# A change to a kernel

A Trainium2 kernel in raw Bass. Each change is traced through the code before it is run; then its result is given, and at the end why.

## The inputs

The reference program's inputs, by name, type and shape:

~~~text
L0_attn_x: float32 [4, 512, 128]
L0_attn_W_state: float32 [128, 128]
L0_attn_b_state: float32 [128]
L0_attn_W_gate: float32 [128, 128]
L0_attn_b_gate: float32 [128]
L0_ffn_ln1_w: float32 [128]
L0_ffn_ln1_b: float32 [128]
L0_ffn_in_proj_w: float32 [384, 128]
L0_ffn_in_proj_b: float32 [384]
L0_ffn_out_proj_w: float32 [128, 128]
L0_ffn_out_proj_b: float32 [128]
L0_ffn_ln2_w: float32 [128]
L0_ffn_ln2_b: float32 [128]
L0_ffn_router_w: float32 [8, 128]
L0_ffn_w1: float32 [8, 128, 256]
L0_ffn_w2: float32 [8, 256, 128]
L1_attn_w_qkv: float32 [128, 3072]
L1_attn_b_qkv: float32 [3072]
L1_attn_w_out: float32 [1024, 128]
L1_attn_b_out: float32 [128]
L1_ffn_Wp1: float32 [128, 128]
L1_ffn_bp1: float32 [128]
L1_ffn_Wp2: float32 [128, 8]
L1_ffn_bp2: float32 [8]
L1_ffn_W1: float32 [8, 128, 256]
L1_ffn_b1: float32 [8, 256]
L1_ffn_W2: float32 [8, 256, 128]
L1_ffn_b2: float32 [8, 128]
L1_ffn_Wo: float32 [128, 128]
L1_ffn_bo: float32 [128]
~~~

## The kernel

This version passes the check below. Parts that the changes do not touch are left out, as marked.

~~~python
from contextlib import ExitStack
import numpy as np
import concourse.bass as bass
from concourse import mybir
ALU = mybir.AluOpType
ACT = mybir.ActivationFunctionType
F32 = mybir.dt.float32
F32R = mybir.dt.float32r
I32 = mybir.dt.int32
X = mybir.AxisListType.X
P = 128
B, T, D = 4, 512, 128
CH = T // P
BD = B * D
H0, HD0 = 16, 8
E = 8
F = 256
FT = F // P
H1, HD1 = 16, 64
PAIRS = H1 // 2
UNIT = 256
UNITS = B * T // UNIT
TB = P // H1
KB = UNIT // TB
MB = KB // 4
VECTOR_SPREADS = (4, 6)
OB = MB // 2
EPS = 1e-5
NEG = -3.0e38
MASKED = -1.0e30
XNT_STEP = (0, 19, 28, 37)
PX_STEP = (0, 27, 35, 46)
ATT_EXP_STEP = (53, 69, 88, 105)
ATTT_STEP = (98, 120, 143, 168)
H2T_STEP = (134, 151, 174, 194)
ROUTER_EXP_STEP = 204
MOE_STEP = 207
MOE_PERIOD = 9
GATE_TANH_STEP = [MOE_STEP + MOE_PERIOD * c + 1 for c in range(CH)]
MOE_LAG = 20
FREE_US = 0.3
COPY_BANKS = 2
COPIES = ([(kind, c) for c in range(CH) for kind in ("xnT", "px")]
          + [("attT", 0), ("attT", 1), ("h2T", 0), ("attT", 2), ("h2T", 1), ("attT", 3), ("h2T", 2), ("h2T", 3)])
COPY_AT = {use: n for n, use in enumerate(COPIES)}
MISC_BANKS = 4
MISC = ([("bias", 0, 0)] + [("qkv", 0, b) for b in range(B)] + [("qkv", 1, b) for b in range(B)]
# ... lines 48 to 50 left out
MISC_AT = {use: n for n, use in enumerate(MISC)}
def build(nc, ins, out):
    with ExitStack() as ctx:
        def sb(name, *shape, dt=F32):
            return ctx.enter_context(nc.sbuf_tensor(name, list(shape), dt))
        def sem(name):
            return ctx.enter_context(nc.semaphore(name))
        bank = [ctx.enter_context(nc.psum_tensor(f"bank{i}", [P, 512], F32)) for i in range(8)]
        first = ExitStack()
        def first_sb(name, *shape):
            return first.enter_context(nc.sbuf_tensor(name, list(shape), F32))
# ... lines 62 to 94 left out
        def over(tensor, shape, first=0):
            flat = tensor[:]
            while len(flat.shape) > 2:
                free = "abcd"[:len(flat.shape) - 1]
                flat = flat.rearrange(f"p {' '.join(free)} -> p {' '.join(free[:-2])} ({free[-2]} {free[-1]})")
            names = "abcd"[:len(shape)]
            flat = flat[:, first:first + int(np.prod(shape))]
            return flat.rearrange(f"p ({' '.join(names)}) -> p {' '.join(names)}", **dict(zip(names, shape)))
# ... lines 103 to 115 left out
        heads_words = sb("heads_words", P, CH * B * 3 * D + CH * 10 * D)
# ... lines 117 to 208 left out
        xc = sb("xc", P, UNIT)
        posb = sb("posb", P, PAIRS, P)
        vt = over(xn_tok, (2, H1 * HD1))
        vb = over(w2, (KB, HD1))
        sc1 = over(heads_words, (KB, H1), CH * B * 3 * D + UNIT * H1)
        m1 = over(heads_words, (3, KB), CH * B * 3 * D + UNIT * H1 + KB * H1)
        pex = over(w1, (4, 4, P)).rearrange("p r k (t g) -> p r k t g", t=TB)
        ptT = over(heads_words, (2, 4, P))
        onT = over(z_tok, (UNIT, PAIRS))
        v_dram = nc.dram_tensor("v_by_token", (2, P, H1 * HD1), F32, kind="Internal").ap()
        S, TR, O, PR = bank[0:2], bank[2:4], [bank[4], bank[7]], bank[5:7]
        FB = [bank[2], bank[3], bank[4], bank[7]]
        YB = [bank[0], bank[1], bank[7], bank[4]]
        QB = [bank[5], bank[2], bank[4], bank[5]]
        KB4 = [bank[6], bank[3], bank[7], bank[6]]
        VB = [bank[0], bank[1], bank[6], bank[5]]
        w_split = sem("w_qkv_split")
        halves_ready = sem("unit_split")
        empty_unit = sem("empty_unit_ready")
        masks_in = sem("masks_loaded")
        xc_ready = sem("unit_staged")
        posb_ready = sem("positions_ready")
        q_ready = sem("q_projected")
        q_free = sem("q_copied")
        k_ready = sem("k_projected")
# ... lines 234 to 241 left out
        sc_max = sem("block_scores_ready")
        sc_sub = sem("unit_scores_centred")
        sc_exp = sem("unit_exp_ready")
        prob = sem("unit_probs_ready")
        small = sem("softmax_step")
        small_split = sem("split_step")
        spread_v = sem("vector_spread_probs")
        spread_p = sem("gpsimd_spread_probs")
        turned = sem("probs_turned")
# ... lines 251 to 258 left out
        def tile_of(t, n):
            return t[:].rearrange("p c b d -> p (c b) d")[:, bass.ds(n, 1), :].rearrange("p a d -> p (a d)")
        def wait_spread(engine, u, m):
            if m in VECTOR_SPREADS:
                engine.wait_ge(spread_v, len(VECTOR_SPREADS) * u + VECTOR_SPREADS.index(m) + 1)
            else:
                others = [n for n in range(MB) if n not in VECTOR_SPREADS]
                engine.wait_ge(spread_p, len(others) * u + others.index(m) + 1)
        def copy_of(n, half, h):
            src = O[n % 2][half * HD1:(half + 1) * HD1, :].rearrange("p (k t q h) -> p k t q h", k=4, t=TB, h=2)
            dst = onT[h * HD1:(h + 1) * HD1, n * 64:(n + 1) * 64, :].rearrange("p (k j t) q -> p k j (t q)", k=4, j=2)
            return dst[:, :, half, :], src[:, :, :, :, h].rearrange("p k t q -> p k (t q)")
        block = ctx.enter_context(nc.Block())
        def misc_bank(use):
            return bank[3 + MISC_AT[use] % MISC_BANKS]
        def turn_bank(c):
            return bank[7] if c < CH - 1 else bank[1]
        def copy_bank(use):
            return bank[1 + COPY_AT[use] % COPY_BANKS]
        @block.sync
        def _(sp):
# ... lines 280 to 297 left out
            for dst, name in ((qT, "mask_q"), (kT, "mask_k")):
                sp.dma_start(dst[HD1:P].rearrange("p (k t) h -> p k (t h)", t=TB),
                             ins[name].unsqueeze(1).broadcast_to(wide)).then_inc(masks_in, 16)
            sp.wait_ge(empty_unit, 1)
            sp.wait_ge(xn2T_done, 1)
            sp.dma_start(xc[:], xn2T[:, 0, :]).then_inc(xc_ready, 16)
            def v_store():
                sp.dma_start(v_dram.rearrange("b p n -> p b n"), vt[:]).then_inc(v_out, 16)
            def v_load():
                sp.dma_start(vb[:], v_dram.rearrange("b (k t) (g d) -> (t g) (b k) d", t=TB, d=HD1)
                             ).then_inc(v_in, 16)
            def y_store(u):
                sp.dma_start(out[bass.ds(u, 1), :, :, :].rearrange("u b p d -> p (u b) d"),
                             s_all[:].rearrange("p c b d -> p (c b) d")[:, bass.ds(2 * u, 2), :]).then_inc(d_out, 16)
# ... lines 312 to 323 left out
            with sp.Fori(0, UNITS - 1) as u:
# ... lines 325 to 330 left out
                sp.wait_ge(v_out, u * 16 + 32)
                sp.wait_ge(pvd, u * MB + MB + 2)
                sp.sem_inc(vb_free, 1)
                v_load()
                sp.wait_ge(y_done, 2 * u + 2)
                y_store(u)
            sp.wait_ge(v_in, 16 * UNITS)
            sp.wait_ge(xc_ready, 16 * (UNITS + 1))
            sp.wait_ge(y_done, 2 * UNITS)
            y_store(UNITS - 1)
            sp.wait_ge(d_out, 16 * UNITS)
        N_EARLY, N_MOE, N_LATE = 7 * 16, 2 * 16, 12 * 16
        @block.gpsimd
        def _(gp):
            nc.gpsimd.memset(ident[:], 0.0).then_inc(ident_zero, 1)
            nc.gpsimd.memset(exps[:], -0.5).then_inc(consts, 1)
            gp.wait_ge(ident_zero, 1)
            nc.gpsimd.affine_select(out=ident[:], in_=ident[:], compare_op=ALU.not_equal, fill=1.0, base=0,
                                    pattern=[[-1, P]], channel_multiplier=1).then_inc(consts, 1)
            nc.gpsimd.memset(zero_state[:], 0.0).then_inc(consts, 1)
            for e in range(E):
                nc.gpsimd.memset(falling[:, e:e + 1], float(E - e)).then_inc(consts, 1)
            gp.wait_ge(consts, 3)
            steps = [0]
            def own(ins_):
                steps[0] += 1
                ins_.then_inc(pool, 1)
                gp.wait_ge(pool, steps[0])
            def deviation(ln, c):
                gp.wait_ge(var_ready, ln * CH + c + 1)
                nc.gpsimd.tensor_tensor(rstd[:, ln, c, :], var[:, ln, c, :], exps[:], ALU.pow).then_inc(rstd_ready, 1)
            def second_norm(c):
                gp.wait_ge(rstd_ready, c + 1)
                own(nc.gpsimd.tensor_tensor(again[:, c, :], mv[:, 0, c, :, 1], rstd[:, 0, c, :], ALU.mult))
                own(nc.gpsimd.tensor_tensor(again[:, c, :], again[:, c, :], rstd[:, 0, c, :], ALU.mult))
                own(nc.gpsimd.tensor_scalar(again[:, c, :], again[:, c, :], EPS, None, ALU.add))
                nc.gpsimd.tensor_tensor(again[:, c, :], again[:, c, :], exps[:], ALU.pow).then_inc(again_ready, 1)
            deviation(0, 0)
            gp.wait_ge(d_early, N_EARLY)
            nc.gpsimd.tensor_copy(ln1_b[:], cols0[:, 2:3].broadcast_to([P, P])).then_inc(ln1_b_ready, 1)
            nc.gpsimd.memset(sc[:], MASKED).then_inc(consts, 1)
            second_norm(0)
# ... lines 373 to 377 left out
            def qk_products(c):
                gp.wait_ge(misc_free, MISC_AT[("qkv", c, B - 1)] + 1)
                n = 0
                for s in range(B):
                    q = qkv[:, c, s:s + 1, 0:D].broadcast_to([P, s + 1, D])
                    ins_ = nc.gpsimd.tensor_tensor(prod[:, c, n:n + s + 1, :], q, qkv[:, c, 0:s + 1, D:2 * D], ALU.mult)
                    n += s + 1
                ins_.then_inc(qk_prod, 1)
            def pv_products(c):
                gp.wait_ge(prob_ready, c + 1)
                n = 0
                for s in range(B):
                    for u in range(s + 1):
                        prb = sc[:, c, s, u, :].unsqueeze(2).broadcast_to([P, H0, HD0])
                        dst = att[:, c, 0, :] if s == 0 else prod[:, c, n, :]
                        ins_ = nc.gpsimd.tensor_tensor(
                            dst.rearrange("p (h d) -> p h d", h=H0), prb,
                            qkv[:, c, u, 2 * D:3 * D].rearrange("p (h d) -> p h d", h=H0), ALU.mult)
                        n += 1
                ins_.then_inc(pv_prod, 1)
            def plus_bias(c):
                gp.wait_ge(normed, c + 1)
                nc.gpsimd.tensor_tensor(
                    xnb[:, c], xn_tok[:, c], rows0[:, 3 * D:4 * D].unsqueeze(1).broadcast_to([P, B, D]),
                    ALU.add).then_inc(xnb_ready, 1)
            plus_bias(0)
            plus_bias(1)
# ... lines 405 to 417 left out
            deviation(1, 3)
            gp.wait_ge(d_late, N_LATE)
            nc.gpsimd.tensor_scalar(w_out[:], w_out[:], 0.5, None, ALU.mult).then_inc(halved, 1)
            nc.gpsimd.tensor_scalar(rows1[:, 0:D], rows1[:, 0:D], 0.5, None, ALU.mult).then_inc(halved, 1)
            def positions_of(chunk):
                nc.gpsimd.tensor_tensor(posb[:], chunk.broadcast_to([P, PAIRS, P]),
                                        bqk[:, 1, :].unsqueeze(2).broadcast_to([P, PAIRS, P]),
                                        ALU.add).then_inc(posb_ready, 1)
            positions_of(pos[:, 0:1, :])
            nc.gpsimd.memset(xn2T[:, UNITS, :], 0.0).then_inc(empty_unit, 1)
            for c in range(CH):
                deviation(2, c)
                gp.wait_ge(normed, 2 * CH + c + 1)
                if c == 0:
                    gp.wait_ge(bc_done, 1)
                nc.gpsimd.tensor_tensor(
                    xnb2[:, c], xn2_tok[:, c], rows1[:, D:2 * D].unsqueeze(1).broadcast_to([P, B, D]),
                    ALU.add).then_inc(xnb2_ready, 1)
            def spread_pool(u, m):
                gp.wait_ge(turned, u * MB + m + 1)
                nc.gpsimd.tensor_tensor(
                    pex[:, m % 4], sc1[:, 4 * m:4 * m + 4, :].unsqueeze(2).broadcast_to([P, 4, TB, H1]),
                    own_token[:].unsqueeze(1).unsqueeze(3).broadcast_to([P, 4, TB, H1]), ALU.mult).then_inc(spread_p, 1)
            def output(u, b):
                s = tile_of(s_all, 2 * u + b)
                gp.wait_ge(s_free, 2 * u + b + 3)
                nc.gpsimd.tensor_tensor(s, s, tile_of(z1, 2 * u + b), ALU.mult).then_inc(gated, 1)
                gp.wait_ge(gated, 2 * u + b + 1)
                nc.gpsimd.tensor_tensor(s, s, tile_of(x_tok, 2 * u + b), ALU.add).then_inc(y_done, 1)
            gp.wait_ge(k_free, 4)
            positions_of(pos[:, 1:2, :])
            with gp.Fori(0, UNITS - 1) as u:
                gp.wait_ge(prob, u + 1)
                for m in range(4):
                    spread_pool(u, m)
                gp.wait_ge(k_free, 4 * u + 8)
                positions_of(pos[:, bass.ds(u + 2, 1), :])
                spread_pool(u, 5)
                spread_pool(u, 7)
                output(u, 0)
                output(u, 1)
            gp.wait_ge(prob, UNITS)
            for m in range(MB):
                if m not in VECTOR_SPREADS:
                    spread_pool(UNITS - 1, m)
            for b in range(2):
                output(UNITS - 1, b)
        @block.tensor
        def _(pe):
            def fill(use):
                n = MISC_AT[use]
                if n >= MISC_BANKS:
                    pe.wait_ge(misc_free, n - MISC_BANKS + 1)
                return misc_bank(use)
            def turn(dst, src):
                for b in range(B):
                    mm = pe.transpose(dst[:, b * P:(b + 1) * P], src[:, b, :], ident[:])
                return mm
            def fill_copy(use):
                n = COPY_AT[use]
                if n >= COPY_BANKS:
                    pe.wait_ge(copied, n - COPY_BANKS + 1)
                return copy_bank(use)
            def turn_xn(c):
                pe.wait_ge(normed, c + 1)
                turn(fill_copy(("xnT", c)), xn_tok[:, c]).then_inc(copy_ready, 1)
            def proj_px(c):
                dst = fill_copy(("px", c))
                pe.wait_ge(copied, COPY_AT[("xnT", c)] + 1)
                pe.matmul(dst[:], w_state[:], xnT[:, c].rearrange("p b t -> p (b t)"),
                          start=True, stop=True).then_inc(copy_ready, 1)
            def per_token(use, lhs, rhs, n):
                dst = fill(use)
                for b in range(B):
                    mm = pe.matmul(dst[:, b * n:(b + 1) * n], lhs[:, b, :], rhs, start=(b == 0), stop=(b == B - 1),
                                   skip_group_check=True)
                mm.then_inc(misc_ready, 1)
            def heads(c):
                for b in range(B):
                    pe.matmul(fill(("qkv", c, b))[:, 0:3 * D], xnT[:, c, b, :], w_in[:],
                              start=True, stop=True).then_inc(misc_ready, 1)
            def turn_att(c):
                pe.wait_ge(att_ready, c + 1)
                turn(fill_copy(("attT", c)), att[:, c]).then_inc(copy_ready, 1)
            def gate(c):
                per_token(("gate", c, 0), xnT[:, c], w_gate[:], D)
            def proj(c):
                pe.wait_ge(copied, COPY_AT[("attT", c)] + 1)
                per_token(("proj", c, 0), attT[:, c], w_op[:], D)
            def turn_h2(c):
                pe.wait_ge(normed, CH + c + 1)
                turn(fill_copy(("h2T", c)), z_tok[:, c]).then_inc(copy_ready, 1)
            def router(c):
                pe.wait_ge(copied, COPY_AT[("h2T", c)] + 1)
                per_token(("router", c, 0), h2T[:, c], w_router[:], E)
# ... lines 513 to 547 left out
            def hidden(i):
                c, e = divmod(i, E)
                for f in range(FT):
                    n = FT * i + f
                    if n < 4:
                        pe.wait_ge(misc_free, len(MISC))
                        pe.wait_ge(copied, len(COPIES))
                    else:
                        pe.wait_ge(hg_ready, n - 3)
                    pe.matmul(bank[1 + n % 4][:], w1[:, (e * F + f * P):(e * F + (f + 1) * P)],
                              h2T[:, c].rearrange("p b t -> p (b t)"), start=True, stop=True).then_inc(hm_ready, 1)
            def mix_out(i):
                e = i % E
                pe.wait_ge(hg_ready, FT * (i + 1))
                if i >= 2:
                    pe.wait_ge(y_free, i - 1)
                for f in range(FT):
                    for b in range(B):
                        mm = pe.matmul(bank[5 + i % 2][:, b * D:(b + 1) * D],
                                       hg[:, (FT * i + f) % 4, b * P:(b + 1) * P], w2[:, e, f, :],
                                       start=(f == 0 and b == 0), stop=(f == FT - 1), skip_group_check=True)
                mm.then_inc(y_ready, 1)
            def turn_state(c):
                pe.wait_ge(chain_state, (c + 1) * P)
                if c:
                    pe.wait_ge(xn2T_done, c)
                turn(turn_bank(c), state[:, c]).then_inc(sT_ready, 1)
            def turn_xn2(c):
                pe.wait_ge(normed, 2 * CH + c + 1)
                pe.wait_ge(sT_free, c + 1)
                turn(turn_bank(c), xn2_tok[:, c]).then_inc(xn2T_ready, 1)
# ... lines 579 to 589 left out
            def w_parts(part, cols):
                return w_hi[:, part, cols], w_lo[:, part, cols]
            def product(dst, left, right, start, stop):
                pairs = [(left[0], right[0]), (left[0], right[1]), (left[1], right[0])]
                for n, (lhs, rhs) in enumerate(pairs):
                    mm = pe.matmul(dst, lhs, rhs, start=start and n == 0, stop=stop and n == 2, skip_group_check=True)
                return mm
# ... lines 597 to 631 left out
            def scores(u, m, first=False):
                if not first or m >= 2:
                    pe.wait_ge(sc_max, u * MB + m - 1)
                for i in range(4):
                    cols = slice((4 * m + i) * TB, (4 * m + i + 1) * TB)
                    mm = pe.matmul(S[m % 2][:, i * P:(i + 1) * P], qT[:, cols, :].rearrange("p t h -> p (t h)"),
                                   kT[:, cols, :].rearrange("p t h -> p (t h)"),
                                   start=(i == 0), stop=(i == 3), skip_group_check=True)
                mm.then_inc(score, 1)
            def turn_probs(u, m, last=False):
                wait_spread(pe, u, m)
                if m == 0 and not last:
                    pe.wait_ge(q_free, 4 * u + 6)
                if m == 1 and not last:
                    pe.wait_ge(k_free, 4 * u + 6)
                pe.wait_ge(tcopy, u * MB + m + 1)
                for i in range(4):
                    mm = pe.transpose(TR[m % 2][:, i * P:(i + 1) * P],
                                      pex[:, m % 4, i].rearrange("p t g -> p (t g)"), ident[:])
                mm.then_inc(turned, 1)
            def values(u, last=False):
                for m in range(MB):
                    if m and m + 1 < MB:
                        turn_probs(u, m + 1)
                    if m == MB - 1:
                        attention_out(u, 0, last)
                    if m == 0:
                        pe.wait_ge(v_in, u * 16 + 16)
                    pe.wait_ge(tcopy, u * MB + m + 3)
                    if m % 2 == 0:
                        pe.wait_ge(even_copied, u * OB + m // 2 + 1)
                        pe.wait_ge(odd_copied, u * OB + m // 2 + 1)
                    if not last and m == 0:
                        pe.wait_ge(q_free, 4 * u + 7)
                    if not last and m == 2:
                        pe.wait_ge(k_free, 4 * u + 7)
                    for i in range(4):
                        half, col = i % 2, 2 * (m % 2) + i // 2
                        mm = pe.matmul(O[m // 2 % 2][half * HD1:(half + 1) * HD1, col * P:(col + 1) * P],
                                       vb[:, 4 * m + i, :], ptT[:, m % 2, i], start=(col == 0), stop=(col == 3),
                                       skip_group_check=True)
                    mm.then_inc(pvd, 1)
                    if not last and m in (1, 3):
                        project_v(u + 1, 2 + m // 2)
            def attention_out(u, b, last=False):
                pe.wait_ge(even_copied, u * OB + 2 * b + 4)
                pe.wait_ge(odd_copied, u * OB + 2 * b + 4)
                if last:
                    pe.wait_ge(s_free, 2 * u + b + 1)
                else:
                    pe.wait_ge(v_free, 4 * u + 8 - b)
                for p in range(PAIRS):
                    mm = pe.matmul(PR[b][:, 0:D], onT[:, b * P:(b + 1) * P, p], w_out[:, p, :],
                                   start=(p == 0), stop=(p == PAIRS - 1))
                mm.then_inc(s_ready, 1)
# ... lines 687 to 725 left out
            for b in range(B):
# ... lines 727 to 734 left out
                mm.then_inc(r_ready, 1)
            pe.wait_ge(sc_max, MB)
            for b in range(B):
                pe.wait_ge(r_done, b + 1)
# ... lines 739 to 747 left out
            with pe.Fori(0, UNITS - 1) as u:
                project_heads(u + 1, 0, (0, 1))
                project_heads(u + 1, 1, (0, 1))
                project_heads(u + 1, 0, (2, 3))
                project_v(u + 1, 0)
                project_v(u + 1, 1)
                project_heads(u + 1, 1, (2,))
                turn_probs(u, 0)
                project_heads(u + 1, 1, (3,))
                turn_probs(u, 1)
                values(u)
                for m in range(MB):
                    scores(u + 1, m)
                    if m == 1:
                        attention_out(u, 1)
            turn_probs(UNITS - 1, 0, last=True)
            turn_probs(UNITS - 1, 1, last=True)
            values(UNITS - 1, last=True)
            attention_out(UNITS - 1, 1, last=True)
        @block.scalar
        def _(act):
            def halves(t):
                return t.rearrange("p b t -> p (b t)")
            def copy_half(use, h, dst, bias=None, scale=1.0):
                c = use[1]
                if h == 0:
                    act.wait_ge(copy_ready, COPY_AT[use] + 1)
                cols = slice(h * 256, (h + 1) * 256)
                o, i = halves(dst[:, c])[:, cols], copy_bank(use)[:, cols]
                ins_ = (nc.scalar.copy(o, i) if bias is None else
                        nc.scalar.activation(o, i, ACT.Identity, bias=bias, scale=scale))
                if h:
                    ins_.then_inc(copied, 1)
            def side(t):
                for c in range(CH):
                    for h in range(2):
# ... lines 784 to 791 left out
                        if t == GATE_TANH_STEP[c] + 2 * h:
                            act.wait_ge(misc_free, MISC_AT[("gate", c, 0)] + 1)
                            cols = slice(2 * h, 2 * h + 2)
                            o = nc.scalar.activation(tg[:, c, cols], tg[:, c, cols], ACT.Tanh, scale=0.5)
                            if h:
                                o.then_inc(tg_ready, 1)
                        if t == MOE_STEP + MOE_PERIOD * E * (c + 1) + MOE_LAG + 2 * h:
                            act.wait_ge(z_ready, c + 1)
                            cols = slice(2 * h, 2 * h + 2)
                            o = nc.scalar.activation(tz[:, c, cols], x1[:, c, cols], ACT.Tanh, scale=0.5)
                            if h:
                                o.then_inc(tz_ready, 1)
                    if t == ATT_EXP_STEP[c]:
                        act.wait_ge(sc_ready, c + 1)
                        nc.scalar.activation(sc[:, c].rearrange("p a b h -> p (a b h)"),
                                             sc[:, c].rearrange("p a b h -> p (a b h)"), ACT.Exp,
                                             scale=float(HD0) ** -0.5).then_inc(pe_ready, 1)
                if t == ROUTER_EXP_STEP:
                    act.wait_ge(lg_ready, 1)
                    nc.scalar.activation(ex[:], ex[:], ACT.Exp).then_inc(ex_ready, 1)
                i, r = divmod(t - MOE_STEP, MOE_PERIOD)
                if 0 <= i < CH * E and r in (0, 2, 4, 6):
                    n, h = FT * i + r // 4, r // 2 % 2
                    if h == 0:
                        act.wait_ge(hm_ready, n + 1)
                        if n >= 4:
                            act.wait_ge(y_ready, n // 2 - 1)
                    cols = slice(h * 256, (h + 1) * 256)
                    o = nc.scalar.activation(hg[:, n % 4, cols], bank[1 + n % 4][:, cols], ACT.Gelu)
                    if h:
                        o.then_inc(hg_ready, 1)
            act.wait_ge(consts, 3)
            nc.scalar.activation(zero_state[:], zero_state[:], ACT.Tanh)
            act.wait_ge(d_early, N_EARLY)
            for h in range(2):
                copy_half(("xnT", 0), h, xnT)
            for h in range(2):
                copy_half(("px", 0), h, px, cols0[:, 0:1])
            for t in range(T):
                act.wait_ge(chain_sum, t + 1)
                nc.scalar.activation(state[:, t // P, :, t % P], bank[0][:, 0:B], ACT.Tanh).then_inc(chain_state, 1)
                side(t)
            for t in range(T, MOE_STEP + MOE_PERIOD * E * CH + MOE_LAG + 3):
                side(t)
            def q_copy(u, quads):
                for quad in quads:
                    act.wait_ge(q_ready, 4 * u + quad + 1)
                    for j in range(2):
                        for h in range(2):
                            pair = 2 * quad + j
                            rows = slice(h * HD1, (h + 1) * HD1)
                            q = nc.scalar.activation(qT[0:HD1, :, 2 * pair + h], QB[quad][rows, j * UNIT:(j + 1) * UNIT],
                                                     ACT.Identity, bias=bq8[rows, pair:pair + 1],
                                                     scale=float(HD1) ** -0.5)
                    q.then_inc(q_free, 1)
            def even_copy(u, n):
                act.wait_ge(pvd, u * MB + 2 * n + 4)
                if n % 2 == 0:
                    act.wait_ge(s_ready, 2 * u + n // 2 + 1)
                for h in range(2):
                    dst, src = copy_of(n, 0, h)
                    o = nc.scalar.copy(dst, src)
                o.then_inc(even_copied, 1)
            def values(u):
                for m in range(MB):
                    act.wait_ge(turned, u * MB + m + 5)
                    act.wait_ge(pvd, u * MB + m + 1)
                    nc.scalar.copy(ptT[:, m % 2].rearrange("p k c -> p (k c)"), TR[m % 2][:]).then_inc(tcopy, 1)
                    if m >= 2 and m % 2 == 0:
                        even_copy(u, m // 2 - 1)
                even_copy(u, OB - 1)
            act.wait_ge(bc_done, 2)
            q_copy(0, range(4))
            act.wait_ge(p1_ready, 1)
            nc.scalar.activation(a1[:], bank[2][:, 0:B], ACT.Gelu, bias=b_p1[:]).then_inc(a1_ready, 1)
            for b in range(B):
                act.wait_ge(d_exp[b], 16)
                for f in range(FT):
                    n = b * FT + f
                    act.wait_ge(f_ready, n + 1)
                    nc.scalar.activation(hg1[:, b, f, :], FB[n % 4][:], ACT.Gelu,
                                         bias=ew[:, b, 2 * F + f:2 * F + f + 1]).then_inc(f_gelu, 1)
            for b in range(B):
                act.wait_ge(z1_ready, b + 1)
                nc.scalar.activation(tz1[:, :, b], z1[:, :, b], ACT.Tanh, scale=0.5).then_inc(tz1_ready, 1)
            act.sem_inc(tcopy, 2)
            act.sem_inc(even_copied, 2)
            with act.Fori(0, UNITS - 1) as u:
                q_copy(u + 1, (0,))
                act.wait_ge(sc_sub, u + 1)
                nc.scalar.activation(sc1[:], sc1[:], ACT.Exp).then_inc(sc_exp, 1)
                q_copy(u + 1, (1, 2, 3))
                values(u)
            act.wait_ge(sc_sub, UNITS)
            nc.scalar.activation(sc1[:], sc1[:], ACT.Exp).then_inc(sc_exp, 1)
            values(UNITS - 1)
        @block.vector
        def _(dve):
            count = [0]
            def own(ins_):
                count[0] += 1
                ins_.then_inc(vec, 1)
                return count[0]
            def stats_of(ln, c, src, b):
                own(nc.vector.bn_stats(stats[:, ln, c, b, :], src[:, c, b, :]))
            def aggr_of(ln, c, b, done):
                dve.wait_ge(vec, done)
                return own(nc.vector.bn_aggr(mv[:, ln, c, b, :], stats[:, ln, c, b, :]))
            def variance(ln, c, done):
                dve.wait_ge(vec, done)
                nc.vector.tensor_scalar(var[:, ln, c, :], mv[:, ln, c, :, 1], EPS, None, ALU.add).then_inc(var_ready, 1)
            def read(use):
                dve.wait_ge(misc_ready, MISC_AT[use] + 1)
                return misc_bank(use)
            def flat(t):
                return t.rearrange("p b t -> p (b t)")
            def ln_stats(ln, c, src):
                for b in range(B):
                    stats_of(ln, c, src, b)
                    yield 0.2
                base = count[0] - B
                for b in range(B):
                    last = aggr_of(ln, c, b, base + b + 1)
                    if b % 2:
                        yield 0.15
                variance(ln, c, last)
                yield 0.07
            def norm(ln, c, src, dst):
                dve.wait_ge(rstd_ready, ln * CH + c + 1)
                for b in range(B):
                    ins_ = nc.vector.tensor_scalar(dst[:, c, b, :], src[:, c, b, :], mv[:, ln, c, b, 0:1],
                                                   rstd[:, ln, c, b:b + 1], ALU.subtract, ALU.mult)
                    if b == B - 1:
                        ins_.then_inc(normed, 1)
                        if ln == 0 and c:
                            assert slot[0] < XNT_STEP[c], (c, slot)
                    yield 0.2
# ... lines 929 to 935 left out
            def until(t):
                while slot[0] < t:
                    yield None
# ... lines 939 to 969 left out
            def pause(steps):
                yield from until(slot[0] + steps)
            def evac_xn2T(c):
                dve.wait_ge(xn2T_ready, c + 1)
                for h in range(2):
                    ins_ = nc.vector.tensor_copy(xn2T[:, 2 * c + h, :], turn_bank(c)[:, h * UNIT:(h + 1) * UNIT])
                    if h:
                        ins_.then_inc(xn2T_done, 1)
                    yield 0.34
            def heads(c):
                dve.wait_ge(again_ready, c + 1)
                for b in range(B):
                    nc.vector.scalar_tensor_tensor(out=qkv[:, c, b, :], in0=read(("qkv", c, b))[:, 0:3 * D],
                                                   scalar=again[:, c, b:b + 1], in1=rows0[:, 0:3 * D],
                                                   op0=ALU.mult, op1=ALU.add).then_inc(misc_free, 1)
                    yield 0.47
            def att_scores(c):
# ... lines 987 to 1002 left out
            def att_probs(c):
                yield from until(ATT_EXP_STEP[c] + 1)
                dve.wait_ge(pe_ready, c + 1)
                last = own(nc.vector.tensor_reduce(rs0[:, c], sc[:, c].rearrange("p s u h -> p s h u"), X, ALU.add))
                yield 0.34
                dve.wait_ge(vec, last)
                last = own(nc.vector.reciprocal(rs0[:, c], rs0[:, c]))
                yield 0.47
                dve.wait_ge(vec, last)
                nc.vector.tensor_tensor(sc[:, c], sc[:, c], rs0[:, c].unsqueeze(2).broadcast_to([P, B, B, H0]),
                                        ALU.mult).then_inc(prob_ready, 1)
                yield 0.34
            def att_values(c):
                dve.wait_ge(pv_prod, c + 1)
                n = 1
                for s in range(1, B):
                    ins_ = nc.vector.tensor_reduce(att[:, c, s, :], prod[:, c, n:n + s + 1, :].rearrange("p u e -> p e u"),
                                                   X, ALU.add)
                    n += s + 1
                    if s < B - 1:
                        yield 0.2 + 0.13 * s
                ins_.then_inc(att_ready, 1)
                assert slot[0] < ATTT_STEP[c], (c, slot)
                yield 0.6
            def gate_sum(c):
                for h in range(2):
                    i = slice(2 * h, 2 * h + 2)
                    ins_ = nc.vector.tensor_tensor(
                        tg[:, c, i], read(("gate", c, 0))[:, h * 256:(h + 1) * 256].rearrange("p (b d) -> p b d", b=2),
                        rows0[:, 4 * D:5 * D].unsqueeze(1).broadcast_to([P, 2, D]), ALU.add)
                    if h:
                        ins_.then_inc(misc_free, 1)
                        assert slot[0] < GATE_TANH_STEP[c], (c, slot)
                    yield 0.34
            def attention_sum(c):
                dve.wait_ge(xnb_ready, c + 1)
                for h in range(2):
                    i = slice(2 * h, 2 * h + 2)
                    ins_ = nc.vector.tensor_tensor(flat(x1[:, c, i]), read(("proj", c, 0))[:, h * 256:(h + 1) * 256],
                                                   flat(xnb[:, c, i]), ALU.add)
                    if h:
                        ins_.then_inc(misc_free, 1)
                    yield 0.34
                dve.wait_ge(misc_free, MISC_AT[("proj", c, 0)] + 1)
                yield from ln_stats(1, c, x1)
            def second(c):
                yield from norm(1, c, x1, z_tok)
                assert slot[0] < H2T_STEP[c], (c, slot)
            def logits(c):
                ins_ = nc.vector.tensor_copy(lg[:, c * B:(c + 1) * B, :],
                                             read(("router", c, 0))[:, 0:B * E].rearrange("p (b e) -> p b e", b=B))
                ins_.then_inc(misc_free, 1)
                yield 0.1
            def side():
# ... lines 1057 to 1109 left out
                def wide(v):
                    return v.unsqueeze(2).broadcast_to([P, CH * B, E])
# ... lines 1112 to 1114 left out
                dve.wait_ge(vec, m)
                nc.vector.tensor_tensor(ex[:], lg[:], wide(r16[:, 0]), ALU.subtract).then_inc(lg_ready, 1)
                assert slot[0] <= ROUTER_EXP_STEP, slot
                yield 0.2
                def first_max(src, top, n, hot):
                    m = own(nc.vector.tensor_tensor(hot[:], src[:], wide(top), ALU.is_equal))
                    dve.wait_ge(vec, m)
                    m = own(nc.vector.tensor_tensor(hot[:], hot[:], fall, ALU.mult))
                    yield 0.2
                    dve.wait_ge(vec, m)
                    m = own(nc.vector.tensor_reduce(r16[:, n], hot[:], X, ALU.max))
                    dve.wait_ge(vec, m)
                    own(nc.vector.tensor_tensor(hot[:], hot[:], wide(r16[:, n]), ALU.is_equal))
                    yield 0.2
# ... lines 1129 to 1150 left out
                def constants():
                    dve.wait_ge(d_late, N_LATE)
                    nc.vector.tensor_scalar(rows1[:, D:2 * D], rows1[:, D:2 * D], 0.3, None, ALU.mult).then_inc(bc_done, 1)
                    yield 0.2
                    nc.vector.tensor_scalar(bq8[:], bqk[:, 0, :], float(HD1) ** -0.5, None, ALU.mult).then_inc(bc_done, 1)
                    yield 0.2
                spare = constants()
# ... lines 1158 to 1187 left out
            for t in range(T):
# ... lines 1189 to 1195 left out
                if t and t % P == 0:
                    dve.wait_ge(copied, COPY_AT[("px", t // P)] + 1)
                nc.vector.tensor_tensor(bank[0][:, 0:B], px[:, t // P, :, t % P], prev, ALU.add).then_inc(chain_sum, 1)
                slot[0] = t
                budget = min(budget + FREE_US, FREE_US)
# ... lines 1201 to 1208 left out
            def k_copy(u, quad, halves=(0, 1)):
                dve.wait_ge(k_ready, 4 * u + quad + 1)
                if quad == 0:
                    dve.wait_ge(posb_ready, u + 1)
                for h in halves:
                    rows = slice(h * HD1, (h + 1) * HD1)
                    pairs = slice(2 * quad, 2 * quad + 2)
                    for b in range(2):
                        k = nc.vector.tensor_tensor(
                            kT[0:HD1, b * P:(b + 1) * P, 4 * quad + h:4 * quad + h + 3:2].rearrange("p t j -> p j t"),
                            KB4[quad][rows, :].rearrange("p (j b t) -> p j b t", j=2, b=2)[:, :, b, :],
                            posb[rows, pairs, :], ALU.add)
                if halves[-1] == 1:
                    k.then_inc(k_free, 1)
            def v_copy(u, n):
                b, half = divmod(n, 2)
                cols = slice(half * 512, (half + 1) * 512)
                dve.wait_ge(v_ready, 4 * u + n + 1)
                nc.vector.tensor_tensor(vt[:, b, cols], VB[n][:], bv_row[:, cols], ALU.add).then_inc(v_free, 1)
            def per_block(t):
                return t.unsqueeze(2).broadcast_to([P, KB, H1])
            def block_scores(u, m):
                dve.wait_ge(score, u * MB + m + 1)
                nc.vector.tensor_reduce(sc1[:, 4 * m:4 * m + 4, :],
                                        S[m % 2][:].rearrange("p (k t g) -> p k g t", k=4, t=TB), X, ALU.max
                                        ).then_inc(sc_max, 1)
            def centre(u):
                dve.wait_ge(sc_max, u * MB + MB)
                nc.vector.tensor_reduce(m1[:, 0], sc1[:], X, ALU.max).then_inc(small, 1)
                dve.wait_ge(small, u * 3 + 1)
                nc.vector.tensor_tensor(sc1[:], sc1[:], per_block(m1[:, 0]), ALU.subtract).then_inc(sc_sub, 1)
            def probs(u):
                dve.wait_ge(sc_exp, u + 1)
                nc.vector.tensor_reduce(m1[:, 1], sc1[:], X, ALU.add).then_inc(small, 1)
                dve.wait_ge(small, u * 3 + 2)
                nc.vector.reciprocal(m1[:, 2], m1[:, 1]).then_inc(small, 1)
                dve.wait_ge(small, u * 3 + 3)
                nc.vector.tensor_tensor(sc1[:], sc1[:], per_block(m1[:, 2]), ALU.mult).then_inc(prob, 1)
            def spread_vector(u, m):
                if m == VECTOR_SPREADS[0]:
                    dve.wait_ge(prob, u + 1)
                dve.wait_ge(turned, u * MB + m + 1)
                nc.vector.tensor_tensor(
                    pex[:, m % 4], sc1[:, 4 * m:4 * m + 4, :].unsqueeze(2).broadcast_to([P, 4, TB, H1]),
                    own_token[:].unsqueeze(1).unsqueeze(3).broadcast_to([P, 4, TB, H1]), ALU.mult).then_inc(spread_v, 1)
            def odd_copy(u, n):
                dve.wait_ge(pvd, u * MB + 2 * n + 4)
                if n % 2 == 0:
                    dve.wait_ge(s_ready, 2 * u + n // 2 + 1)
                for h in range(2):
                    dst, src = copy_of(n, 1, h)
                    o = nc.vector.tensor_copy(dst, src)
                o.then_inc(odd_copied, 1)
            def output(u, b):
                dve.wait_ge(s_ready, 2 * u + b + 3)
                nc.vector.tensor_tensor(tile_of(s_all, 2 * u + b), PR[b][:, 0:D], rows1[:, 0:D],
                                        ALU.add).then_inc(s_free, 1)
            for _ in evac_xn2T(CH - 2):
                pass
# ... lines 1268 to 1283 left out
            dve.wait_ge(vec, m)
            m = own(nc.vector.tensor_tensor(eq, lgs, rt[:, 2, :, 0:1].broadcast_to([1, B, E]), ALU.is_equal))
            dve.wait_ge(vec, m)
            m = own(nc.vector.tensor_tensor(eq, eq, falling[0:1, :].unsqueeze(1).broadcast_to([1, B, E]), ALU.mult))
            dve.wait_ge(vec, m)
            m = own(nc.vector.tensor_reduce(rt[:, 3, :, 0], eq, X, ALU.max))
            dve.wait_ge(vec, m)
            nc.vector.tensor_scalar(sel[:], rt[:, 3, :, 0], -1.0, float(E), ALU.mult, ALU.add).then_inc(sel_ready, 1)
            v_copy(0, 2)
            v_copy(0, 3)
            for m in range(MB):
                block_scores(0, m)
            centre(0)
            def split_unit(n):
                dve.wait_ge(xc_ready, n * 16 + 32)
                nc.vector.tensor_copy(xc_hi[:], xc[:]).then_inc(small_split, 1)
                dve.wait_ge(small_split, n + 1)
                nc.vector.tensor_tensor(xc_lo[:], xc[:], xc_hi[:].bitcast(F32), ALU.subtract).then_inc(halves_ready, 1)
            dve.wait_ge(v_ready, 4)
            dve.wait_ge(xnb2_ready, CH)
            for n in range(6):
                part, cols = n // 2, slice(n % 2 * 512, (n % 2 + 1) * 512)
                m = own(nc.vector.tensor_copy(w_hi[:, part, cols], w_qkv[:, part, cols]))
                dve.wait_ge(vec, m)
                nc.vector.tensor_tensor(w_lo[:, part, cols], w_qkv[:, part, cols], w_hi[:, part, cols].bitcast(F32),
                                        ALU.subtract).then_inc(w_split, 1)
            split_unit(0)
            for b in range(B):
                dve.wait_ge(d_exp[b], 16)
                dve.wait_ge(r_ready, b + 1)
                nc.vector.tensor_scalar(rT[:, b, :], bank[5 + b % 2][:], ew[:, b, 2 * F + 2:2 * F + 3], None,
                                        ALU.add).then_inc(r_done, 1)
            dve.sem_inc(s_free, 2)
            dve.wait_ge(xnb2_ready, CH)
            for b in range(B):
                dve.wait_ge(o_ready, b + 1)
                nc.vector.scalar_tensor_tensor(out=z1[:, :, b, :], in0=YB[b][:].rearrange("p (c d) -> p c d", c=CH),
                                               scalar=0.3, in1=xnb2[:, :, b, :], op0=ALU.mult, op1=ALU.add).then_inc(z1_ready, 1)
            for b in range(B):
                dve.wait_ge(tz1_ready, b + 1)
                nc.vector.scalar_tensor_tensor(out=z1[:, :, b], in0=tz1[:, :, b], scalar=1.0, in1=z1[:, :, b],
                                               op0=ALU.add, op1=ALU.mult)
            dve.wait_ge(halved, 2)
            dve.sem_inc(odd_copied, 2)
            def unit(u, last=False):
                if last:
                    probs(u)
                else:
                    k_copy(u + 1, 0, (0,))
                    probs(u)
                    k_copy(u + 1, 0, (1,))
                    k_copy(u + 1, 1)
                    k_copy(u + 1, 2)
                    k_copy(u + 1, 3)
                    dve.wait_ge(v_out, u * 16 + 16)
                    v_copy(u + 1, 0)
                    v_copy(u + 1, 1)
                for n in range(OB):
                    if n < len(VECTOR_SPREADS):
                        spread_vector(u, VECTOR_SPREADS[n])
                    odd_copy(u, n)
                    if not last and n < 2:
                        v_copy(u + 1, 2 + n)
                output(u, 0)
                if last:
                    output(u, 1)
                    return
                split_unit(u + 1)
                for m in range(MB):
                    if m == 0:
                        wait_spread(dve, u, VECTOR_SPREADS[-1])
                        wait_spread(dve, u, MB - 1)
                    block_scores(u + 1, m)
                    if m == 1:
                        output(u, 1)
                centre(u + 1)
            with dve.Fori(0, UNITS - 1) as u:
                unit(u)
            unit(UNITS - 1, last=True)
def positions():
    p = np.arange(T, dtype=np.float32)[:, None]
    div = np.exp(np.arange(0, HD1, 2, dtype=np.float32) * np.float32(-(np.log(10000.0) / HD1))).astype(np.float32)
    ang = (p * div).astype(np.float32)
    pe = np.zeros((T, HD1), np.float32)
    pe[:, 0::2] = np.sin(ang)
    pe[:, 1::2] = np.cos(ang)
    both = np.concatenate([pe.T, pe.T], 0).reshape(P, CH, P)
    return np.concatenate([both.repeat(2, 1), both[:, :1]], 1)
def block_masks():
    own = np.zeros((HD1, TB, H1), np.float32)
    own[np.arange(TB), np.arange(TB)] = 1.0
    others = np.zeros_like(own)
    others[:TB] = np.where(own[:TB] == 1.0, 0.0, MASKED)
    return own.reshape(HD1, P), others.reshape(HD1, P)
def kernel(**inputs):
# ... lines 1379 to 1381 left out
    def rows(*vs):
        return np.broadcast_to(np.concatenate(vs)[None, :], (P, sum(v.size for v in vs)))
# ... lines 1384 to 1412 left out
    for name, v in data.items():
        v = np.ascontiguousarray(v)
        arrays[f"in_{name}"] = v
        ins[name] = nc.dram_tensor(f"in_{name}", v.shape, mybir.dt.from_np(v.dtype), kind="ExternalInput").ap()
    out = nc.dram_tensor("out_x", (UNITS, 2, P, D), F32, kind="ExternalOutput").ap()
# ... lines 1418 to 1421 left out
~~~

## The check

Each version is built for the chip and then run in the instruction-level simulator with its race detector on. The run must end, and the outputs must be finite and agree with the reference within bounds. A version can fail by a data race, a semaphore race, a deadlock, NaN or inf, wrong values, a read of memory that it has not written, or a refusal by the build. The simulator fills memory that was never written with NaN and refuses most reads of bytes that still belong to an earlier tile.

## Change 1, to the kernel above

~~~diff
--- before.py
+++ after.py
@@ -218,6 +218,7 @@
         v_dram = nc.dram_tensor("v_by_token", (2, P, H1 * HD1), F32, kind="Internal").ap()
         S, TR, O, PR = bank[0:2], bank[2:4], [bank[4], bank[7]], bank[5:7]
         FB = [bank[2], bank[3], bank[4], bank[7]]
+        HALVES = [slice(0, KB // 2), slice(KB // 2, KB)]
         YB = [bank[0], bank[1], bank[7], bank[4]]
         QB = [bank[5], bank[2], bank[4], bank[5]]
         KB4 = [bank[6], bank[3], bank[7], bank[6]]
@@ -758,7 +759,7 @@
                 values(u)
                 for m in range(MB):
                     scores(u + 1, m)
-                    if m == 1:
+                    if m == MB // 2 - 1:
                         attention_out(u, 1)
             turn_probs(UNITS - 1, 0, last=True)
             turn_probs(UNITS - 1, 1, last=True)
@@ -844,6 +845,9 @@
                                                      ACT.Identity, bias=bq8[rows, pair:pair + 1],
                                                      scale=float(HD1) ** -0.5)
                     q.then_inc(q_free, 1)
+            def exponential(u, h):
+                act.wait_ge(sc_sub, 2 * u + h + 1)
+                nc.scalar.activation(sc1[:, HALVES[h]], sc1[:, HALVES[h]], ACT.Exp).then_inc(sc_exp, 1)
             def even_copy(u, n):
                 act.wait_ge(pvd, u * MB + 2 * n + 4)
                 if n % 2 == 0:
@@ -877,13 +881,13 @@
             act.sem_inc(tcopy, 2)
             act.sem_inc(even_copied, 2)
             with act.Fori(0, UNITS - 1) as u:
+                exponential(u, 0)
                 q_copy(u + 1, (0,))
-                act.wait_ge(sc_sub, u + 1)
-                nc.scalar.activation(sc1[:], sc1[:], ACT.Exp).then_inc(sc_exp, 1)
+                exponential(u, 1)
                 q_copy(u + 1, (1, 2, 3))
                 values(u)
-            act.wait_ge(sc_sub, UNITS)
-            nc.scalar.activation(sc1[:], sc1[:], ACT.Exp).then_inc(sc_exp, 1)
+            exponential(UNITS - 1, 0)
+            exponential(UNITS - 1, 1)
             values(UNITS - 1)
         @block.vector
         def _(dve):
@@ -1226,24 +1230,27 @@
                 dve.wait_ge(v_ready, 4 * u + n + 1)
                 nc.vector.tensor_tensor(vt[:, b, cols], VB[n][:], bv_row[:, cols], ALU.add).then_inc(v_free, 1)
             def per_block(t):
-                return t.unsqueeze(2).broadcast_to([P, KB, H1])
+                return t.unsqueeze(2).broadcast_to([P, KB // 2, H1])
             def block_scores(u, m):
                 dve.wait_ge(score, u * MB + m + 1)
                 nc.vector.tensor_reduce(sc1[:, 4 * m:4 * m + 4, :],
                                         S[m % 2][:].rearrange("p (k t g) -> p k g t", k=4, t=TB), X, ALU.max
                                         ).then_inc(sc_max, 1)
-            def centre(u):
-                dve.wait_ge(sc_max, u * MB + MB)
-                nc.vector.tensor_reduce(m1[:, 0], sc1[:], X, ALU.max).then_inc(small, 1)
-                dve.wait_ge(small, u * 3 + 1)
-                nc.vector.tensor_tensor(sc1[:], sc1[:], per_block(m1[:, 0]), ALU.subtract).then_inc(sc_sub, 1)
+            def centre(u, h):
+                k = HALVES[h]
+                dve.wait_ge(sc_max, u * MB + (h + 1) * MB // 2)
+                nc.vector.tensor_reduce(m1[:, 0, k], sc1[:, k], X, ALU.max).then_inc(small, 1)
+                dve.wait_ge(small, u * 5 + h + 1)
+                nc.vector.tensor_tensor(sc1[:, k], sc1[:, k], per_block(m1[:, 0, k]), ALU.subtract).then_inc(sc_sub, 1)
+            def sums(u, h):
+                dve.wait_ge(sc_exp, 2 * u + h + 1)
+                nc.vector.tensor_reduce(m1[:, 1, HALVES[h]], sc1[:, HALVES[h]], X, ALU.add).then_inc(small, 1)
             def probs(u):
-                dve.wait_ge(sc_exp, u + 1)
-                nc.vector.tensor_reduce(m1[:, 1], sc1[:], X, ALU.add).then_inc(small, 1)
-                dve.wait_ge(small, u * 3 + 2)
+                dve.wait_ge(small, u * 5 + 4)
                 nc.vector.reciprocal(m1[:, 2], m1[:, 1]).then_inc(small, 1)
-                dve.wait_ge(small, u * 3 + 3)
-                nc.vector.tensor_tensor(sc1[:], sc1[:], per_block(m1[:, 2]), ALU.mult).then_inc(prob, 1)
+                dve.wait_ge(small, u * 5 + 5)
+                for k in HALVES:
+                    nc.vector.tensor_tensor(sc1[:, k], sc1[:, k], per_block(m1[:, 2, k]), ALU.mult).then_inc(prob, 1)
             def spread_vector(u, m):
                 if m == VECTOR_SPREADS[0]:
                     dve.wait_ge(prob, u + 1)
@@ -1293,7 +1300,9 @@
             v_copy(0, 3)
             for m in range(MB):
                 block_scores(0, m)
-            centre(0)
+                if m == MB // 2 - 1:
+                    centre(0, 0)
+            centre(0, 1)
             def split_unit(n):
                 dve.wait_ge(xc_ready, n * 16 + 32)
                 nc.vector.tensor_copy(xc_hi[:], xc[:]).then_inc(small_split, 1)
@@ -1326,11 +1335,12 @@
             dve.wait_ge(halved, 2)
             dve.sem_inc(odd_copied, 2)
             def unit(u, last=False):
-                if last:
-                    probs(u)
-                else:
+                sums(u, 0)
+                if not last:
                     k_copy(u + 1, 0, (0,))
-                    probs(u)
+                sums(u, 1)
+                probs(u)
+                if not last:
                     k_copy(u + 1, 0, (1,))
                     k_copy(u + 1, 1)
                     k_copy(u + 1, 2)
@@ -1348,15 +1358,16 @@
                 if last:
                     output(u, 1)
                     return
-                split_unit(u + 1)
                 for m in range(MB):
                     if m == 0:
                         wait_spread(dve, u, VECTOR_SPREADS[-1])
                         wait_spread(dve, u, MB - 1)
                     block_scores(u + 1, m)
-                    if m == 1:
+                    if m == MB // 2 - 1:
+                        split_unit(u + 1)
+                        centre(u + 1, 0)
                         output(u, 1)
-                centre(u + 1)
+                centre(u + 1, 1)
             with dve.Fori(0, UNITS - 1) as u:
                 unit(u)
             unit(UNITS - 1, last=True)
~~~

### Trace

1. Hunks in order.
 - `HALVES` is added: two slices of the 32 blocks (KB = 256/8 = 32, MB = 8), so 0..15 and 16..31.
 - PE: `attention_out(u, 1)` moves from after `scores(u + 1, 1)` to after `scores(u + 1, 3)`; it writes PR[1] = bank 6 and increments `s_ready`.
 - ACT: `exponential(u, h)` exponentiates half of `sc1`, waits on `sc_sub` at 2u+h+1 and increments `sc_exp`. Half 0 comes before `q_copy(u + 1, (0,))`.
 - DVE: `centre(u, h)` and `sums(u, h)` work by halves on `sc1` and `m1`, and `small` now counts 5 per unit.
 - DVE: `probs` multiplies `sc1` in two instructions, each with `.then_inc(prob, 1)`.
 - DVE: the prologue calls `centre(0, 0)` after block 3; `unit` is reordered, and `split_unit(u + 1)` moves to after `block_scores(u + 1, 3)`.
 - The GpSimd block has no hunk.

2. Shapes. `m1[:, 0, k]` is [128, 16]. `per_block` broadcasts it to [128, 16, 16], which matches `sc1[:, k]`. All operands are SBUF on DVE and ACT, which is legal. `m1[:, 0]` is written by halves in `centre` before its own read, `m1[:, 1]` by both `sums`, and `m1[:, 2]` by the reciprocal. Nothing is read before it is written.

3. Counts of `small`. Unit 0: centre halves bring 1 and 2, with waits at 1 and 2. Sums bring 3 and 4; the reciprocal waits at 4 and brings 5; the multiply waits at 5. Unit 1: centre waits at 6 and 7, sums bring 8 and 9, the reciprocal waits at 9 and brings 10. Unit 7 starts from 35 and ends at 40. Each wait names the increment it needs.

4. Counts of `sc_max`, `sc_sub` and `sc_exp`. `centre(u, 0)` waits for 8u+4 and `centre(u, 1)` for 8u+8, which are blocks 3 and 7. Half 0 holds exactly blocks m = 0..3 (`4 * m:4 * m + 4`). `exponential` waits at 1 and 2 in unit 0, 3 and 4 in unit 1, 15 and 16 in unit 7, and `sums` waits on `sc_exp` at the same numbers. Does ACT on half 0 meet DVE still writing `block_scores` 4..7? Those go to blocks 16..31, disjoint bytes.

5. Does the moved `attention_out` deadlock? PE issues `scores(u + 1, 3)` after `sc_max` for block 1, then waits on `even_copied`, `odd_copied` at 8u-independent values from the same unit's copies and on `v_free` 4u+7. DVE has issued those before its block scores. DVE reads blocks 0..3, then runs `split_unit`, `centre` and `output(u, 1)`, which waits on `s_ready` 2u+4. PE supplies that right after its score 3. No cycle shows. `split_unit(u + 1)` waits for `xc_ready`, whose loop load lies in lines left out of the sync block; the printed `y_store` wait comes later in that loop and needs `output(u, 1)`, so nothing printed makes a cycle.

6. Now `prob`. The writer is
 `for k in HALVES:` ... `per_block(m1[:, 2, k]), ALU.mult).then_inc(prob, 1)`.
 So unit u raises it from 2u to 2u+2. The readers, unchanged, are `gp.wait_ge(prob, u + 1)` in the loop, `gp.wait_ge(prob, UNITS)` after it, and `dve.wait_ge(prob, u + 1)` in `spread_vector`. The old writer gave one per unit. Is the reader still covered?

7. Unit 0. GpSimd waits for 1, met by the multiply of blocks 0..15. It then spreads m = 0..3, reading blocks 0..15. That is covered. For m = 5 and 7 it first waits on `k_free` 8, raised by DVE's `k_copy(1, 3)` behind both multiplies. DVE's `spread_vector(0, 4)` reads blocks 16..19, written by the second multiply, while its own `prob` wait of 1 names only the first. The Trainium skill says of the Vector engine that its pipeline flush does not make a same-engine read after write safe without a semaphore or an intervening op. `k_copy` and `v_copy` do lie between, so this one is doubtful rather than certain.

8. Unit 1 on GpSimd. The wait is `prob` ≥ 2. Unit 0 alone already left 2. Does anything else hold `spread_pool(1, 0)` until unit 1's multiply? Its other wait is `turned` ≥ 9. ACT's `turned` wait of `u * MB + m + 5` for bank m implies 4 counts before unit 0's turns, so 9 is the turn of m = 4 in unit 0, long done. GpSimd's preceding instruction is `output(0, 1)`, which waits for `s_free` 4, raised by DVE's `output(0, 1)`.

9. Where is DVE at that point? `output(0, 1)` sits after `block_scores(1, 3)` and `centre(1, 0)`. Still ahead are `block_scores(1, 4..7)`, `centre(1, 1)`, `sums(1, ·)` and both multiplies of unit 1; ACT still has `exponential(1, 0)` to do or is doing it. So `spread_pool(1, 0)` may read `sc1[:, 0:4]` while ACT writes the exponentials in place and before DVE scales them. Neither write is ordered with the read.

10. Could `spread_pool(1, 1..3)` or a later wait close it? They wait for `turned` 10, 11 and 12, again turns of unit 0. `k_free` 4u+8 = 12 comes only after m = 3. No line orders the first four spreads. A middle trip, u = 4, waits for 5 while unit 3 left 8; the last waits for 8 while unit 6 left 14. Every unit after 0 is uncovered. DVE's own spreads for unit 1 pass their `prob` wait too, but follow the multiplies in the queue.

11. Kind of failure. `prob` is raised by DVE only, in its queue's order, so a given value belongs to a definite increment; the flaw is that the value is too low for the data. That makes it an unordered read and write of `sc1` rather than an ambiguous wait. GpSimd and ACT or DVE touch the same SBUF bytes with no semaphore between them. Wrong attention weights would follow as well, but a race detector meets the accesses first.

12. Weighing. The halves, the `small` counts and the moved output close. The doubled `prob` does not: from unit 1 on, GpSimd's spreads of blocks 0..15 are unordered with the exponential and the final multiply, independent of schedule. The same-engine read in unit 0 stays doubtful. The forecast is a data race on `sc1`, with wrong values as the second possibility.

Verdict before the run: it fails with a data race (chance of passing: 3 in 100).

### Result

The version failed with a data race.

~~~text
RaceCondition: Single-core race (core 0)
READ(heads_words) without proper synchronization with prior op WRITE(heads_words) which is Activation instruction #758, but this READ is only synchronized with Activation instructions through #757.
Prior Instruction I-3182 : ACT Activation wait:S[unit_scores_centred]>=R[Activation_tmp_3179] out=[dt.float32@heads_words_set+10240:[[11264, 128], [1, 256]]] in=[dt.float32@heads_words_set+10240:[[11264, 128], [1, 256]], 0, 1, 0] func=ActivationFunctionType.Exp  update:S[unit_exp_ready]++1
Current Instruction I-384 :  PL TensorTensor wait:S[probs_turned]>=R[Pool_tmp_381] out=[dt.float32@w1_set:[[2048, 128], [1, 512]]] in=[dt.float32@heads_words_set+10240:[[11264, 128], [16, 4], [0, 8], [1, 16]], dt.float32@own_token_set:[[8, 128], [0, 4], [1, 8], [0, 16]]] op=AluOpType.mult  update:S[gpsimd_spread_probs]++1
~~~

## Trying a fix

Steps 8 to 10 found it: Pool's I-384 is `spread_pool(u, 0)`, and I-3182, Activation #758, is `exponential(u, 0)` on the same words from 10240. Pool is synchronized only through #757. One `prob` increment per unit, on the second multiply, restores all three unchanged waits.

~~~diff
--- before.py
+++ after.py
@@ -1251,5 +1251,6 @@
                 dve.wait_ge(small, u * 5 + 5)
                 for k in HALVES:
-                    nc.vector.tensor_tensor(sc1[:, k], sc1[:, k], per_block(m1[:, 2, k]), ALU.mult).then_inc(prob, 1)
+                    scaled = nc.vector.tensor_tensor(sc1[:, k], sc1[:, k], per_block(m1[:, 2, k]), ALU.mult)
+                scaled.then_inc(prob, 1)
             def spread_vector(u, m):
                 if m == VECTOR_SPREADS[0]:
~~~

Unit u now raises `prob` from u to u+1 behind both multiplies, which follow both exponentials through `sc_exp`. The waits of GpSimd and of `spread_vector` then cover the whole of `sc1`. The first multiply has no increment of its own, as the earlier instructions of `k_copy` have none. The remaining risk is the moved `split_unit` and `attention_out`, whose partners partly lie in lines left out; the printed counts close. Chance of passing: 91 in 100.

The patched version passed the check.

The run confirms that one `prob` increment per unit removes the race and that the halves and moved calls pass with it; the patched version was not run on a chip. The patch cures the fault. It gives up a signal per half: GpSimd's spreads of blocks 0..15 now wait for the second multiply too. The three `prob` waits are another place: with both increments kept, a wait for 2u + 2 covers both halves of unit u, and 2u + 1 is enough for GpSimd's spreads of blocks 0..15.

## Why change 1 failed

Where a wait alone orders a read after a write, its count must be one that is reached only once that write has finished. The rule comes from the code and the message. Before the change one whole multiply raised `prob` once per unit, so the count in `gp.wait_ge(prob, u + 1)` was that of its own unit. The Trainium skill says engines run in parallel and synchronise only through semaphores, so a chip could spread unfinished probabilities too (not run).

The trace in hindsight. Steps 6, 8 and 9 decided it, and they hold.

Step 5 is false in "DVE has issued those": `even_copied` is raised by ACT in `even_copy`; only `odd_copied` and `v_free` come from DVE. It is also false in "8u-independent values": both copy waits are 4u + 6. It leaned on left-out sync lines for the absence of a cycle; the patched version ran to its end.

Recounted and sound: `small` ends at 40; in the failing version `prob` is 8 after unit 3 and 14 after unit 6, against waits of 5 and 8.

Step 7's doubt about `spread_vector(0, 4)` is not settled by the message. In the patched version the wait `u + 1` there is met only by the second multiply's increment, so the doubt is gone.

To carry over. When one instruction with a semaphore increment is split into several, recount every wait on that semaphore on all engines, including blocks the diff does not touch, at the second trip as well as the first.
